# A change to a kernel

A Trainium2 kernel in raw Bass. Each change is traced through the code before it is run; then its result is given, and at the end why.

## The inputs

From the reference program:

~~~python
kernel_name = 'mk_prb_d2_jaxref_r8_62faa0'
~~~

The reference program's inputs, by name, type and shape:

~~~text
L0_attn_encoding: float32 [4, 1024, 128]
L0_attn_R: float32 [128, 128]
L0_ffn_gate_w: float32 [16, 128]
L0_ffn_w_gate: float32 [16, 128, 64]
L0_ffn_w_up: float32 [16, 128, 64]
L0_ffn_w_down: float32 [16, 64, 128]
L0_ffn_ws_gate: float32 [128, 64]
L0_ffn_ws_up: float32 [128, 64]
L0_ffn_ws_down: float32 [64, 128]
L1_attn_w_q: float32 [128, 128]
L1_attn_s_q: float32 []
L1_attn_b_q: float32 [128]
L1_attn_w_k: float32 [128, 128]
L1_attn_s_k: float32 []
L1_attn_b_k: float32 [128]
L1_attn_w_v: float32 [128, 128]
L1_attn_s_v: float32 []
L1_attn_b_v: float32 [128]
L1_attn_w_o: float32 [128, 128]
L1_attn_s_o: float32 []
L1_attn_b_o: float32 [128]
L1_ffn_g1: float32 [128]
L1_ffn_g2: float32 [128]
L1_ffn_w_down: float32 [128, 64]
L1_ffn_wq: float32 [64, 64]
L1_ffn_wk: float32 [64, 64]
L1_ffn_wv: float32 [64, 64]
L1_ffn_w_up: float32 [64, 128]
L1_ffn_router_w: float32 [128, 8]
L1_ffn_w1: float32 [8, 128, 256]
L1_ffn_w2: float32 [8, 256, 128]
L1_ffn_w3: float32 [8, 128, 256]
~~~

## The kernel

This version passes the check below. Parts that the changes do not touch are left out, as marked.

~~~python
from contextlib import ExitStack
import numpy as np
import concourse.bass as bass
from concourse import mybir
F32 = mybir.dt.float32
BF16 = mybir.dt.bfloat16
ALU = mybir.AluOpType
ACT = mybir.ActivationFunctionType
AX_X = mybir.AxisListType.X
P = 128
B, S, D = 4, 1024, 128
T = S // P
HALF = 512
HEADS = 16
PARTS = 3
HD = 8
HF = HD + 1
HDC = 4
HFC = HDC + 1
ROWS = PARTS * PARTS * HF
ROWSC = PARTS * PARTS * HFC
GH = 4
GROUPS = HEADS // GH
GR = GH * PARTS * HF
GRC = GH * PARTS * HFC
CW = P // GH
OC = GH * HF
# ... lines 28 to 30 left out
L = 64
# ... lines 32 to 72 left out
class Steps:
    def __init__(self, eng, sem, base):
        self.eng, self.sem, self.base, self.n = eng, sem, base, 0
    def done(self, ins):
        ins.then_inc(self.sem, 1)
        self.n += 1
    def wait(self):
        self.eng.wait_ge(self.sem, self.base + self.n)
def build(nc, h):
    with ExitStack() as ctx:
# ... lines 83 to 99 left out
        cos = const_f[:, P + OC:P + OC + 2 * T].rearrange("p (t f) -> p t f", f=2)
        sin = const_f[:, P + OC + 2 * T:P + OC + 4 * T].rearrange("p (t f) -> p t f", f=2)
# ... lines 102 to 125 left out
        res = sb("res", S)
        qkv = sb("qkv", 3 * S)
        buf = sb("buf", T * S)
        q_parts = sb("q_parts", T * HEADS * PARTS * HF, BF16)
        k_parts = sb("k_parts", T * HEADS * PARTS * HF, BF16)
# ... lines 131 to 133 left out
        o_sb = sb("o_sb", S)
# ... lines 135 to 138 left out
        rstd_c = sb("rstd_c", T)
# ... lines 140 to 143 left out
        rsum_g = sb("rsum_g", T * GH)
        nmax0 = sb("nmax0", T)
        sum0 = sb("sum0", T)
        rsum = sb("rsum", T)
        routes = sb("routes", T * PARTS * CW, BF16)
        slot = lambda n: buf[:, n * S:(n + 1) * S]
        p0 = [slot(0), slot(1)]
        pT0 = slot(2)
        encR = slot(3)
        sg = [slot(4)[:, 0:HALF], slot(4)[:, HALF:]]
        gu = [slot(5)[:, 0:HALF], slot(5)[:, HALF:]]
        hid = [slot(6)[:, 0:HALF], slot(6)[:, HALF:]]
        yT = slot(7)
        routeT = kT[:, 0:S]
# ... lines 158 to 165 stand in the diff
        heads_out, heads_outT = q_tok, k_tok
        heads_c = v_tok[:, 0:T * L]
        heads_cT = slot(5)[0:L, :]
        xn0 = qT[:, 2 * S:4 * S].bitcast(F32)
        x0 = kT[:, 2 * S:4 * S].bitcast(F32)
        k_rest = slot(7)
        mT = k_tok[:, 0:HALF].bitcast(BF16)
        v_c = k_tok[:, HALF:]
        q_parts_c, k_parts_c = x_b[:].bitcast(BF16), xnT[:].bitcast(BF16)
        PC = T * GROUPS * GRC
        qpc = q_parts_c[:, 0:PC].rearrange("p (n a d) -> p n a d", a=PARTS, d=HFC)
        kpc = k_parts_c[:, 0:PC].rearrange("p (n a d) -> p n a d", a=PARTS, d=HFC)
        q_turn_c, k_turn_c = q_parts[0:GR, 0:S], q_parts[0:GR, S:2 * S]
        qp = q_parts[:].rearrange("p (n a d) -> p n a d", a=PARTS, d=HF)
        kp = k_parts[:].rearrange("p (n a d) -> p n a d", a=PARTS, d=HF)
        heads4 = lambda ap: ap.rearrange("p (t n d) -> p t n d", t=T, d=HD)
        turned4 = turned.rearrange("p (t n d) -> p t n d", t=T, d=HDC)
        v_st = v_ones[:].rearrange("p (k j c) -> p k j c", j=GH, c=CW)
        mp = m_parts[:].rearrange("p (t j a) -> p t j a", a=PARTS, j=GH)
        rt = routes[:].rearrange("p (t a e) -> p t a e", a=PARTS, e=CW)
# ... lines 186 to 192 stand in the diff
        ps = [ctx.enter_context(nc.psum_tensor(f"ps{n}", [P, S], F32)) for n in range(4)]
        names = """first_in weights_in x_in out_stored setup_done var0_ready std0_ready var_ready std_ready
# ... lines 195 to 201 stand in the diff
        s = {n: sem(n) for n in names}
        block = ctx.enter_context(nc.Block())
# ... lines 204 to 210 stand in the diff
        FRONT = LOGITS + 1
        ROUTES = 5
        AHEAD = 10
        FRONT_PS = 3
        Y_BANK, SPREAD_BANK, LOGIT_BANK = 4, 5, 2
        def front_stages(step):
            count = FRONT + ROUTES - AHEAD
            return [AHEAD + k for k in range(count) if k * 2 * C1 // count == step]
        QKV_BANKS = (0, 1, 2, 3, 6, 7)
        QKV_C_BANKS = (2, 3, 6, 7)
        PIECES = [[(j, t, half, lo, min(lo + HALF, (t + 1) * P if causal else S))
                   for j in range(GH) for t in range(T) for half, lo in enumerate(range(0, (t + 1) * P if causal else S, HALF))]
                  for causal in (False, True)]
        UNITS = [[(kc, j, max(kc * P, half * HALF) if causal else half * HALF, (half + 1) * HALF)
                  for kc in range(T) for j in range(GH) for half in range(2) if not (causal and kc * P >= (half + 1) * HALF)]
                 for causal in (False, True)]
        NP, NU = [len(p) for p in PIECES], [len(u) for u in UNITS]
        UNIT_BANKS = (0, 1, 2), (0, 1)
# ... lines 229 to 234 stand in the diff
        def banks_of_units(kind, last):
            return LAST_BANKS if kind == 1 and last else UNIT_BANKS[kind]
        def piece_bank(kind, g, i):
            if kind == 1 and g > 0:
                return bank((PIECE_BANKS + (MORE_BANK,))[i % 3]), 3
            if kind == 1 or i < EARLY:
# ... lines 241 to 245 left out
        def plan(kind, g):
            todo = [[] for _ in range(NU[kind] + 1)]
            def spread(items, lo, hi):
                for k, item in enumerate(items):
                    todo[lo + k * (hi - lo) // len(items)].append(item)
            first, last = (kind, g) == (0, 0), (kind, g) == (1, GROUPS - 1)
            after = kind if g < GROUPS - 1 else 1
            pieces = [] if last else [("piece", i) for i in range(NP[after])]
            end = [("values", 0), ("values", 1), ("outputs", 0), ("outputs", 1)] if not first else []
# ... lines 255 to 273 left out
        def _(sp):
# ... lines 275 to 284 left out
            for n, (dst, src) in enumerate(loads):
                sp.dma_start(dst, src).then_inc(s["first_in" if n < N_FIRST else "weights_in"], 16)
            def store(b):
                sp.wait_ge(s["out_ready"], CREDIT + b + 1)
                sp.dma_start(out_view[bass.ds(b, 1)].rearrange("b p t d -> (b p) t d"),
                             res[:].rearrange("p (t d) -> p t d", d=D)).then_inc(s["out_stored"], 16)
            def max_rows(b):
                for kind, features in enumerate((HF, HFC)):
                    a = 2 * b + kind
                    with sp.Fori(0, GROUPS) as g:
                        sp.wait_ge(s["mt_ready"], a * GROUPS + g + 1)
                        for j in range(GH):
                            rows = slice(features - 1, features + 2 * PARTS * features, PARTS * features)
                            sp.dma_start(qT[rows, bass.ds((g * GH + j) * S, S)], mT[j * PARTS:(j + 1) * PARTS, :]).then_inc(s["m_rows"], 16)
# ... lines 299 to 306 left out
            sp.wait_ge(s["out_stored"], 16 * B + 16)
        @block.gpsimd
        def _(pool):
            with pool.Fori(0, B) as b:
                for kind, (ready, values, hd) in enumerate(((1, v_tok, HD), (2, v_c, HDC))):
                    a = 2 * b + kind
                    with pool.Fori(0, GROUPS) as g:
                        pool.wait_ge(s["left_done"], (2 * b + ready) * 2 * (PARTS - 1))
                        pool.wait_ge(s["pv_done"], CREDIT + (a * GROUPS + g) * T)
                        pool.tensor_copy(v_st[:, :, :, 0:hd], values.rearrange("p (t n) -> p t n", t=T)
                                         [:, :, bass.ds(g * GH * hd, GH * hd)].rearrange("p t (j c) -> p t j c", c=hd)).then_inc(s["v_staged"], 1)
        @block.vector
# ... lines 319 to 326 stand in the diff
            dve.wait_ge(s["max_done"], CREDIT)
            dve.wait_ge(s["pv_done"], CREDIT)
            dve.memset(rt[:, :, 0, E0:E0 + 1], 1.0).then_inc(s["setup_done"], 1)
            dve.memset(v_st[:, :, :, HD:HF], 1.0).then_inc(s["setup_done"], 1)
            dve.wait_ge(s["first_in"], 16 * N_FIRST)
            def tiles(ap):
                return ap.rearrange("p (t c) -> p t c", t=T)
            def half_statistics(st, src, half):
                for t in range(half * T // 2, (half + 1) * T // 2):
                    st.done(dve.bn_stats(stats[:, 6 * t:6 * t + 6], src[:, t * D:(t + 1) * D]))
            def statistics(st, src):
                half_statistics(st, src, 0)
                half_statistics(st, src, 1)
                join_statistics(st)
            def join_statistics(st):
                st.wait()
                even, odd = field[:, :, 1], field[:, :, 4]
                st.done(dve.tensor_tensor(means, even, odd, ALU.add))
                st.done(dve.tensor_tensor(apart, even, odd, ALU.subtract))
                st.done(dve.tensor_tensor(variances, field[:, :, 2], field[:, :, 5], ALU.add))
                st.wait()
                st.done(dve.tensor_scalar(means, means, 0.5, None, ALU.mult))
                st.done(dve.scalar_tensor_tensor(apart, apart, 0.25, apart, ALU.mult, ALU.mult))
                st.wait()
                st.done(dve.scalar_tensor_tensor(variances, variances, 1.0 / D, apart, ALU.mult, ALU.add))
                st.wait()
            field = stats[:].rearrange("p (t k) -> p t k", k=6)
            means, variances, apart = (mv[:, n * T:(n + 1) * T] for n in range(3))
            def inverse_deviation(st, root_done, count, dst=rstd):
                dve.wait_ge(s[root_done], count)
                st.done(dve.reciprocal(dst[:], var[:]))
                st.wait()
            def variance(st, done):
                join_statistics(st)
                dve.tensor_scalar(var[:], variances, EPS, None, ALU.add).then_inc(s[done], 1)
# ... lines 362 to 367 left out
            def top2(st, score, experts, rev, scale, eps, steps=range(ROUTES)):
                n = T * experts
                view = lambda k: small[:, k * T * E0:k * T * E0 + n].rearrange("p (t e) -> p t e", e=experts)
                eq, key, hot1, left = view(2), view(3), view(4), view(5)
# ... lines 372 to 374 left out
                def best(src, value):
                    st.done(dve.tensor_reduce(value, src, AX_X, ALU.max))
                    st.wait()
                    st.done(dve.tensor_tensor(eq, src, wide(value), ALU.is_equal))
                    st.wait()
                    st.done(dve.tensor_tensor(key, eq, order, ALU.mult))
                def first_of_equals(hot):
                    st.done(dve.tensor_reduce(col(4), key, AX_X, ALU.max))
                    st.wait()
                    st.done(dve.tensor_tensor(hot, key, wide(col(4)), ALU.is_equal))
                for step in steps:
                    st.wait()
                    if step == 0:
                        best(score, col(2))
                    elif step == 1:
                        first_of_equals(hot1)
                        st.wait()
# ... lines 392 to 394 left out
                    elif step == 3:
                        first_of_equals(eq)
                        st.wait()
                        st.done(dve.tensor_tensor(hot1, hot1, eq, ALU.add))
                        st.done(dve.scalar_tensor_tensor(col(5), col(2), eps, col(3), ALU.add, ALU.add))
                        st.wait()
                        st.done(dve.tensor_tensor(key, hot1, score, ALU.mult))
                        st.done(dve.reciprocal(col(6), col(5)))
                    else:
                        st.done(dve.scalar_tensor_tensor(left, key, scale, wide(col(6)), ALU.mult, ALU.mult))
                        st.wait()
                        for part in range(PARTS):
# ... lines 407 to 412 left out
                            st.wait()
                            st.done(dve.tensor_tensor(left, left, dst, ALU.subtract))
                            st.wait()
            def mixture(b, base, chunks, hid_rows, beside=None, first_half=None):
                route_steps = steps_of_routes(beside) if beside is not None else None
                for n in range(2 * chunks):
# ... lines 419 to 421 left out
                    dve.tensor_tensor(gu[n % 2][0:m, :], sg[n % 2][0:m, :], ps[n % 2][0:m, HALF:], ALU.mult).then_inc(s["gu_ready"], 1)
# ... lines 423 to 426 left out
                    dve.tensor_tensor(hid[n % 2][0:m, :], gu[n % 2][0:m, :], bank(SPREAD_BANK)[0:m, :], ALU.mult).then_inc(s["hid_ready"], 1)
# ... lines 428 to 434 left out
            def front(b, stage):
# ... lines 436 to 449 left out
                elif TILES <= stage < LOGITS and part == 2:
                    dve.wait_ge(s["p0_ready"], b * T + t + 1)
                    st.done(dve.reciprocal(rsum[:, t:t + 1], sum0[:, t:t + 1]))
                    st.wait()
                    dve.wait_ge(s["o0_psum"], b * T + t + 1)
                    dve.scalar_tensor_tensor(x0[:, t * D:(t + 1) * D], ps[FRONT_PS][:, 0:D], rsum[:, t:t + 1],
                                             x_b[:, t * D:(t + 1) * D], ALU.mult, ALU.add).then_inc(s["o0_used"], 1)
            LN_STEPS = 14
            def front_routes(b, step, st):
                e0, score = small[:, 0:T * E0], small[:, T * E0:2 * T * E0]
                if step == 0:
                    dve.wait_ge(s["e_ready"], 2 * b + 1)
                    st.done(dve.tensor_scalar(e0, e0, 1.0, None, ALU.add))
                    st.wait()
# ... lines 464 to 469 left out
            def batch(b, last):
                st = Steps(dve, s["dve_steps"], b * DVE_STEPS)
                def left_of(kind, part):
                    n = 2 * b + kind
                    for u, (src, left, parts) in enumerate(splits(kind)):
                        dve.wait_ge(s["part_done"], 2 * (PARTS * n + part) + u + 1)
                        if part:
                            dve.wait_ge(s["left_done"], 2 * ((PARTS - 1) * n + part - 1) + u + 1)
                        dve.tensor_tensor(left, left if part else src, parts(part), ALU.subtract).then_inc(s["left_done"], 1)
# ... lines 479 to 484 left out
                def maxima(kind, g):
                    G = (2 * b + kind) * GROUPS + g
                    ms = Steps(dve, s["m_steps"], G * M_STEPS)
                    dve.wait_ge(s["max_done"], CREDIT + pieces_before(b, kind, g) + NP[kind])
                    m, r = nm[:, 0], m_rest[:].rearrange("p (t j) -> p t j", j=GH)
                    two = T // 2 if kind == 1 else 0
                    ms.done(dve.tensor_tensor(m[:, two:], m[:, two:], nm[:, 1, two:], ALU.min))
                    ms.wait()
                    ms.done(dve.tensor_copy(mp[:, :, :, 0], m))
                    ms.wait()
                    ms.done(dve.tensor_tensor(r, m, mp[:, :, :, 0], ALU.subtract))
                    ms.wait()
                    ms.done(dve.tensor_copy(mp[:, :, :, 1], r))
                    ms.wait()
                    ms.done(dve.tensor_tensor(r, r, mp[:, :, :, 1], ALU.subtract))
                    ms.wait()
                    assert ms.n == M_STEPS
                    dve.tensor_copy(mp[:, :, :, 2], r).then_inc(s["m_split"], 1)
                    dve.wait_ge(s["mt_psum"], G + 1)
                    dve.tensor_copy(mT[0:MR, :], piece_bank(kind, g, NP[kind])[0][0:MR, :].bitcast(BF16)).then_inc(s["mt_ready"], 1)
                def stack_keys(g, m):
                    dve.wait_ge(s["kc_psum"], (b * GROUPS + g) * TURNS + m + 1)
                    if m == 0:
                        dst, src = k_turn_c, side_bank(g, "k", m)[0:GR, :].bitcast(BF16)
                    else:
# ... lines 510 to 521 stand in the diff
                            stack_keys(how[0], how[1])
                        elif what == "outputs" and how[0] == 1:
                            outputs(G - 1, *((g - 1, kind) if step > 0 else (GROUPS - 1, 0)))
# ... lines 525 to 532 stand in the diff
                        beside(0, g, 1)
                    beside(0, GROUPS - 1, GROUPS - 1)
                    for g in range(GROUPS):
                        beside(1, g, g)
                    if following is not None:
                        front(following, 0)
                        front(following, 1)
                    outputs((2 * b + 2) * GROUPS - 1, GROUPS - 1, 1)
                def outputs(G, g, kind):
                    hd, dst = ((HD, heads_out), (HDC, heads_c))[kind]
                    dve.wait_ge(s["ot_psum"], G + 1)
                    o = bank(SIDE_BANK)[:, 0:T * OC].rearrange("p (t j c) -> p t j c", j=GH, c=HF)
                    inv = rsum_g[:].rearrange("p (t j) -> p t j", j=GH)
                    dve.reciprocal(inv, o[:, :, :, HD]).then_inc(s["rsum_done"], 1)
                    dve.wait_ge(s["rsum_done"], G + 1)
                    dst = tiles(dst)[:, :, bass.ds(g * GH * hd, GH * hd)].rearrange("p t (j d) -> p t j d", d=hd)
                    dve.tensor_tensor(dst, o[:, :, :, 0:hd], inv.unsqueeze(3).to_broadcast([P, T, GH, hd]), ALU.mult).then_inc(s["norm_done"], 1)
                def residual0(half):
                    tok = slice(half * HALF, (half + 1) * HALF)
                    dve.wait_ge(s["ytok_psum"], 3 * b + half + 1)
                    dve.wait_ge(s["o0_used"], b * T + T)
                    st.done(dve.tensor_tensor(x1[:, tok], x0[:, tok], ps[FRONT_PS][:, tok], ALU.add))
                    st.wait()
                    half_statistics(st, x1, half)
                mixture(b, 0, C0, lambda c: P if c < C0 - 1 else M0, first_half=lambda: residual0(0))
                residual0(1)
                variance(st, "var_ready")
                inverse_deviation(st, "std_ready", 3 * b + 1)
                normalise(x1, xn, "tok_ready")
                st.done(dve.tensor_tensor(var[:], rstd[:], rstd[:], ALU.mult))
                st.wait()
                st.done(dve.tensor_tensor(var[:], var[:], variances, ALU.mult))
# ... lines 565 to 570 stand in the diff
                        ins = dve.scalar_tensor_tensor(dst[:, t * D:(t + 1) * D], bank(QKV_BANKS[t % len(QKV_BANKS)])[:, n * D:(n + 1) * D], scale4[:, n:n + 1],
                                                       bias4[:, n * D:(n + 1) * D], ALU.mult, ALU.add)
                    ins.then_inc(s["qkv_used"], 1)
                dve.wait_ge(s["qkv_used"], T * b + T)
                left_of(0, 0)
# ... lines 576 to 610 stand in the diff
                st.wait()
                statistics(st, res)
                st.done(dve.tensor_tensor(var[:], means, means, ALU.mult))
                st.wait()
                dve.scalar_tensor_tensor(var[:], var[:], EPS, variances, ALU.add, ALU.add).then_inc(s["var_ready"], 1)
                if not last:
                    front(b + 1, 7)
                inverse_deviation(st, "std_ready", 3 * b + 3)
                for t in range(T):
                    ins = dve.scalar_tensor_tensor(q_tok[:, t * D:(t + 1) * D], res[:, t * D:(t + 1) * D], rstd[:, t:t + 1], g2[:],
                                                   ALU.mult, ALU.mult)
                    if t % (T // 2) == T // 2 - 1:
                        ins.then_inc(s["tok_ready"], 1)
                st.done(dve.scalar_tensor_tensor(x1[:], ps[2][:], scale4[:, 3:4], x1[:], ALU.mult, ALU.add))
                st.wait()
                st.done(dve.tensor_tensor(tiles(x1[:]), tiles(x1[:]), bias4[:, 3 * D:4 * D].unsqueeze(1).to_broadcast([P, T, D]), ALU.add))
                st.wait()
                st.done(dve.tensor_tensor(x1[:], x1[:], res[:], ALU.add))
                z = small[:, 0:T * E1].rearrange("p (t e) -> p t e", e=E1)
                prob = small[:, T * E0:T * E0 + T * E1].rearrange("p (t e) -> p t e", e=E1)
                wide1 = lambda c: c.unsqueeze(2).to_broadcast([P, T, E1])
# ... lines 632 to 634 left out
                st.wait()
                dve.tensor_tensor(z, logits, wide1(tops[:, 0:T]), ALU.subtract).then_inc(s["shift1_ready"], 1)
                dve.wait_ge(s["e_ready"], 2 * b + 2)
                st.done(dve.tensor_reduce(tops[:, T:2 * T], z, AX_X, ALU.add))
                st.wait()
                st.done(dve.reciprocal(tops[:, 0:T], tops[:, T:2 * T]))
                st.wait()
                st.done(dve.tensor_tensor(prob, z, wide1(tops[:, 0:T]), ALU.mult))
                st.wait()
# ... lines 644 to 647 left out
                dve.wait_ge(s["ytok_psum"], 3 * b + 3)
                dve.tensor_tensor(res[:], x1[:], ps[1][:], ALU.add).then_inc(s["out_ready"], 1)
# ... lines 650 to 656 left out
            dve.tensor_scalar(w_down[:], w_down[:], g1[:, 0:1], None, ALU.mult).then_inc(s["setup_done"], 1)
# ... lines 658 to 661 left out
        def _(act):
# ... lines 663 to 695 left out
            def mixture(b, which, base, chunks, hid_rows, beside=None):
                for n in range(2 * chunks):
                    m = hid_rows(n % chunks)
                    act.wait_ge(s["gu_psum"], STEPS * b + base + n + 1)
                    act.activation(sg[n % 2][0:m, :], ps[n % 2][0:m, 0:HALF], ACT.Silu).then_inc(s["sg_ready"], 1)
# ... lines 701 to 708 left out
            def leave(b, which, half):
                act.wait_ge(s["down_done"], STEPS * b + (half + 1) * (C0, C1)[which] + (0, 2 * C0)[which])
                act.activation(yT[:, half * HALF:(half + 1) * HALF], bank(Y_BANK), ACT.Copy).then_inc(s["y_ready"], 1)
            def routes_out(b, n):
                act.wait_ge(s["rt_psum"], 2 * b + n + 1)
                act.activation(routeT[0:PARTS * CW, :], bank(SPREAD_BANK)[0:PARTS * CW, :].bitcast(BF16), ACT.Copy).then_inc(s["rt_ready"], 1)
            def batch(b, last):
                def part_of(kind, part):
                    n = 2 * b + kind
                    if part == 0:
                        act.wait_ge(s[("qkv_used", "turned_ready")[kind]], (b + 1) * (T, 1)[kind])
                    for u, (src, left, parts) in enumerate(splits(kind)):
                        if part:
                            act.wait_ge(s["left_done"], 2 * ((PARTS - 1) * n + part - 1) + u + 1)
                        act.activation(parts(part), left if part else src, ACT.Copy).then_inc(s["part_done"], 1)
                def stacks(g):
                    for n in range(2 + 2 * GH):
                        act.wait_ge(s["stack_psum"], (b * GROUPS + g) * (2 + 2 * GH) + n + 1)
                        src = ps[n % 2 * 2]
                        if n < 2:
                            act.activation((q_turn, k_turn)[n], src[0:GR, 0:HALF].bitcast(BF16), ACT.Copy).then_inc(s["stack_ready"], 1)
                        else:
                            act.activation((qT, kT)[n % 2][:, bass.ds((g * GH + n // 2 - 1) * S, S)], src[:],
                                           ACT.Copy).then_inc(s["stack_ready"], 1)
                def stack_queries(g, m):
                    act.wait_ge(s["qc_psum"], (b * GROUPS + g) * TURNS + m + 1)
                    if m == 0:
                        dst, src = q_turn_c, side_bank(g, "q", m)[0:GR, :].bitcast(BF16)
                    else:
                        at = g * GH * S + (m - 1) * HALF
                        dst, src = qT[:, at:at + HALF], side_bank(g, "q", m)
                    act.activation(dst, src, ACT.Copy).then_inc(s["qc_ready"], 1)
                def outputs(G):
                    act.wait_ge(s["pv_done"], CREDIT + (G + 1) * T)
                    act.activation(o_sb[:], ps[2][:], ACT.Copy).then_inc(s["o_evac"], 1)
                def group(kind, g, step):
                    G = (2 * b + kind) * GROUPS + g
                    first = (b * GROUPS + g) * NU[kind]
                    todo = plan(kind, step)
                    banks = banks_of_units(kind, step == GROUPS - 1)
                    for i, (kc, j, lo, hi) in enumerate(UNITS[kind]):
                        for what, *how in todo[i]:
                            if what == "stack" and how[2] == "q":
# ... lines 752 to 757 stand in the diff
                        if j == 0:
                            act.wait_ge(s["pv_done"], CREDIT + G * T + kc - 1)
                        act.activation(slot(kc % 2 * GH + j)[:, lo:hi], bank(banks[i % len(banks)])[:, 0:hi - lo], ACT.Exp,
                                       scale=SCALES[kind]).then_inc(s[P_READY[kind]], 1)
                SCALES = float(1.0 / np.sqrt(np.float32(HD))), float(1.0 / np.sqrt(np.float32(HDC)))
                def attentions():
# ... lines 764 to 771 left out
                root(b, 0)
                root(b, 1)
                evacuate(b, 0, xnT)
                act.wait_ge(s["ct_psum"], b + 1)
                act.activation(cT[0:L, :], ps[2][0:L, :], ACT.Copy).then_inc(s["ct_ready"], 1)
                for part in range(PARTS):
# ... lines 778 to 784 stand in the diff
                if not last:
                    front(b + 1, 2)
                    front(b + 1, 3)
                evacuate(b, 2, heads_cT, L)
                if not last:
                    front(b + 1, 4)
# ... lines 791 to 806 left out
        def _(pe):
# ... lines 808 to 858 left out
            def mixture(b, which, base, chunks, hid_rows, wg, wu, wd, spread, xT, beside=None):
                def down(n):
                    half, c = n // chunks, n % chunks
                    m = hid_rows(c)
                    if c == 0 and half == 1:
                        pe.wait_ge(s["y_ready"], 4 * b + 2 * which + 1)
# ... lines 865 to 867 left out
                def back(first, end):
                    pe.wait_ge(s["y_ready"], 4 * b + 2 * which + end * 2 // T)
                    for t in range(first, end):
                        ins = pe.transpose(ps[(FRONT_PS, 1)[which]][:, t * P:(t + 1) * P], yT[:, t * P:(t + 1) * P], ident_f)
                    ins.then_inc(s["ytok_psum"], 1)
                for n in range(2 * chunks):
# ... lines 874 to 876 left out
                    if n == 1 and which == 0:
                        pe.wait_ge(s["out_ready"], CREDIT + b)
                    pe.matmul(ps[n % 2][0:m, 0:HALF], wg[:, c * P:c * P + m], xT[:, tok], start=True, stop=True)
                    pe.matmul(ps[n % 2][0:m, HALF:], wu[:, c * P:c * P + m], xT[:, tok], start=True, stop=True).then_inc(s["gu_psum"], 1)
# ... lines 881 to 887 left out
                    pe.matmul(bank(SPREAD_BANK)[0:m, :], spread(c, m), routeT[0:PARTS * CW, tok], start=True, stop=True).then_inc(s["spread_psum"], 1)
# ... lines 889 to 892 left out
            def batch(b, last):
# ... lines 894 to 898 left out
                def stacks(g, n):
                    pe.wait_ge(s["stack_ready"], (b * GROUPS + g) * (2 + 2 * GH) + n - 1 + CREDIT)
# ... lines 901 to 909 left out
                def stacks_c(g, m, side):
                    count = (b * GROUPS + g) * TURNS + m
                    late = 1 if g == 0 and m >= 2 else 0
                    if side == "q":
                        if m >= 1 or g >= 1:
                            pe.wait_ge(s["qc_ready"], count - late)
                        if g >= 1:
                            pe.wait_ge(s["kc_ready"], count + CREDIT)
                        parts, pick, turned_parts, done = q_parts_c, pick_qc, q_turn_c, "qc_psum"
                    else:
                        if g >= 1:
                            pe.wait_ge(s["qc_ready"], count + 1)
                        else:
                            pe.wait_ge(s["kc_ready"], count - late + CREDIT)
# ... lines 924 to 933 left out
                def piece(kind, g, i):
# ... lines 935 to 937 left out
                    if i >= gone and not (kind == 0 and i == EARLY):
                        pe.wait_ge(s["max_done"], CREDIT + pieces_before(b, kind, g) + i - gone + 1)
# ... lines 940 to 971 left out
                def outputs(G, half):
                    if half == 0:
                        pe.wait_ge(s["norm_done"], CREDIT + G)
# ... lines 975 to 979 left out
                def group(kind, g, step):
# ... lines 981 to 985 left out
                    for i in range(NU[kind] + 1):
                        if i == 1:
                            pe.wait_ge(s["m_rows"], 16 * GH * (G + 1))
                            if (kind, step) == (0, GROUPS - 1):
                                pe.wait_ge(s["qc_ready"], b * GROUPS * TURNS + TURNS)
                                pe.wait_ge(s["kc_ready"], b * GROUPS * TURNS + TURNS + CREDIT)
# ... lines 992 to 996 left out
                        for what, *how in todo[i]:
                            if what == "values":
                                values(*before, T - 1, how[0])
                            elif what == "outputs":
                                outputs(G - 1, how[0])
                            elif what == "stack":
                                if how[1:] == [0, "q"] and how[0] > 0:
                                    pe.wait_ge(s["norm_done"], CREDIT + G)
                                if how == [0, 1, "k"]:
                                    pe.wait_ge(s["mt_ready"], G + 1)
                                stacks_c(*how)
                            elif what == "piece":
                                if how[0] == 0:
                                    pe.wait_ge(s["mt_ready"], G + 1)
                                if how[0] == 0 and after == 1:
                                    pe.wait_ge(s["qc_ready"], (b * GROUPS + later + 1) * TURNS)
                                    pe.wait_ge(s["kc_ready"], (b * GROUPS + later + 1) * TURNS + CREDIT)
                                if how[0] == EARLY and after == 0 and step > 0:
                                    pe.wait_ge(s["norm_done"], CREDIT + G)
                                piece(after, later, how[0])
                            else:
                                maxima(after, later)
                def attentions():
                    pe.wait_ge(s["part_done"], 2 * PARTS * (2 * b + 1))
                    each = 2 + 2 * GH
# ... lines 1022 to 1028 stand in the diff
                            pe.wait_ge(s["stack_ready"], CREDIT + b * GROUPS * each + 2 * j + 4)
                        piece(0, 0, i)
                        while out - 8 < (GROUPS * each - 8) * (i + 1) // NP[0]:
                            stacks(out // each, out % each)
# ... lines 1033 to 1042 stand in the diff
                    values(1, GROUPS - 1, T - 1, 0)
                    values(1, GROUPS - 1, T - 1, 1)
                mixture(b, 0, 0, C0, lambda c: P if c < C0 - 1 else M0, wg0, wu0, wd0,
                        lambda c, m: sel0[0:PARTS * CW, c * P:c * P + m], xnT)
                def turned_tile(n, t):
                    if t % (T // 2) == 0:
                        pe.wait_ge(s["tokT_ready"], 8 * b + 2 * n + t * 2 // T + 1)
                turn(xn, ready="tok_ready", count=4 * b)
                for t in range(T):
                    if t < 2:
                        pe.wait_ge(s["tokT_ready"], 8 * b + t + 1)
                    if t >= len(QKV_BANKS):
                        pe.wait_ge(s["qkv_used"], T * b + t - len(QKV_BANKS) + 1)
                    pe.matmul(bank(QKV_BANKS[t % len(QKV_BANKS)])[:, 0:3 * D], xnT[:, t * P:(t + 1) * P], wqkv[:], start=True, stop=True).then_inc(s["qkv_psum"], 1)
                    if t == 1:
                        for half in range(2):
                            ins = pe.matmul(ps[2][0:L, half * HALF:(half + 1) * HALF], w_down[:], xnT[:, half * HALF:(half + 1) * HALF],
                                            start=True, stop=True)
                        ins.then_inc(s["ct_psum"], 1)
                pe.wait_ge(s["ct_ready"], b + 1)
                pe.wait_ge(s["qkv_used"], T * b + T)
                for t in range(T):
                    ins = pe.matmul(bank(QKV_C_BANKS[t // 2])[:, t % 2 * 3 * L:(t % 2 + 1) * 3 * L], cT[0:L, t * P:(t + 1) * P], wqkv1[0:L, :],
                                    start=True, stop=True)
                ins.then_inc(s["qkv_c_psum"], 1)
# ... lines 1068 to 1079 left out
                pe.wait_ge(s["norm_done"], CREDIT + (2 * b + 2) * GROUPS)
# ... lines 1081 to 1140 left out
~~~

## The check

Each version is built for the chip and then run in the instruction-level simulator with its race detector on. The run must end, and the outputs must be finite and agree with the reference within bounds. A version can fail by a data race, a semaphore race, a deadlock, NaN or inf, wrong values, a read of memory that it has not written, or a refusal by the build. The simulator fills memory that was never written with NaN and refuses most reads of bytes that still belong to an earlier tile. The race detector takes semaphore waits and drains, with what follows from them, as order. Queue order serves between TensorE's matmuls and transposes, except in the row-tile case below; on another engine it does not order a compute instruction's write after an earlier compute instruction's read, whatever the distance. It also counts as data races, when nothing orders them, two engines on one PSUM bank and 32-partition quadrant, reads included; two matmuls from different row tiles of one tiling mode into one bank and quadrant; and two Pool instructions in which different Q7 cores both read or both write the same 16 partitions, the cores being counted from each operand's start partition. A wait on an engine's compute instruction covers its earlier compute instructions. Most reads of SBUF or PSUM bytes last written under another tensor's name are refused, padding included.

## Change 1, to the kernel above

~~~diff
--- before.py
+++ after.py
@@ -158,8 +158,10 @@
         tT = qT[:, 0:2 * S].bitcast(F32)
         rest = slot(0)
         small = slot(1)[:, 0:6 * T * E0]
-        spin_a, spin_b = slot(1), slot(2)
-        cT, qk_c, turned = slot(3), slot(4), slot(5)
+        cT, qk_c = slot(3), res[:]
+        parts_room, parts_room_k = q_parts[:].bitcast(F32), k_parts[:].bitcast(F32)
+        turned, rest_c = parts_room[:, 0:S], parts_room[:, S:S + T * HEADS * HDC]
+        spin_a, spin_b, k_rest_c = (parts_room_k[:, n * HALF:(n + 1) * HALF] for n in range(3))
         q_turn = slot(6)[0:GR, 0:HALF].bitcast(BF16)
         k_turn = slot(6)[0:GR, HALF:].bitcast(BF16)
         q_tok, k_tok, v_tok = (qkv[:, n * S:(n + 1) * S] for n in range(3))
@@ -186,7 +188,8 @@
         def splits(kind):
             hd = (HD, HDC)[kind]
             sources = (heads4(q_tok), heads4(k_tok)) if kind == 0 else (turned4[:, :, 0:HEADS, :], turned4[:, :, HEADS:, :])
-            left = [ap[:, 0:HEADS * T * hd].rearrange("p (t n d) -> p t n d", t=T, d=hd) for ap in (rest, k_rest)]
+            left = [ap[:, 0:HEADS * T * hd].rearrange("p (t n d) -> p t n d", t=T, d=hd)
+                    for ap in ((rest, k_rest), (rest_c, k_rest_c))[kind]]
             parts = [lambda part, to=to: to[:, :, part, 0:hd].rearrange("p (t n) d -> p t n d", t=T)
                      for to in ((qp, kp), (qpc, kpc))[kind]]
             return list(zip(sources, left, parts))
@@ -195,7 +198,7 @@
         x_norm_ready xT_psum xT_ready tok_ready tokT_psum tokT_ready
         encr_psum encr_ready s0_psum max0_ready p0_ready pt_psum pt_ready o0_psum o0_used
         logit_psum shift1_ready e_ready route_ready rt_psum rt_ready gu_psum spread_psum sg_ready gu_ready hid_ready down_done
-        y_ready ytok_psum out_ready qkv_psum qkv_used ct_psum ct_ready qkv_c_psum turned_ready part_done left_done
+        y_ready ytok_psum out_ready qkv_psum qkv_used ct_psum ct_ready qkv_c_psum qkv_c_used turned_ready part_done left_done
         stack_psum stack_ready qc_psum qc_ready kc_psum kc_ready
         s_psum max_done m_steps m_split mt_psum mt_ready m_rows st_psum st_psum_causal p_ready p_ready_causal pv_done o_evac ot_psum
         norm_done v_staged proj_psum dve_steps front_steps rsum_done""".split()
@@ -204,7 +207,7 @@
         N_FIRST = 4
         N_WEIGHTS = 17
         CREDIT = 2
-        DVE_STEPS = 91
+        DVE_STEPS = 92
         FRONT_STEPS = 45
         M_STEPS = 5
         TURN_X, ENCODE, TILES, LOGITS = 2, 3, 4, 4 + 3 * T
@@ -229,6 +232,7 @@
         PIECE_BANKS, MORE_BANK = (6, 7), 2
         LAST_BANKS = (0, 1, 2) + PIECE_BANKS
         SIDE_BANK = 3
+        CAUSAL_FROM, CAUSAL_LEFT, CAUSAL_PARTS = 12, (44, 56), (34, 46, 60)
         PRELUDE, EARLY = 10, 12
         def bank(n):
             return ps[n // 2][:, n % 2 * HALF:(n % 2 + 1) * HALF]
@@ -319,8 +323,8 @@
         def _(dve):
             dve.memset(v_ones[:], 0.0).then_inc(s["max_done"], CREDIT)
             dve.memset(routes[:], 0.0).then_inc(s["pv_done"], CREDIT)
-            dve.memset(kp[:, :, 1:, HD:HF], 0.0).then_inc(s["norm_done"], CREDIT)
-            dve.memset(kp[:, :, 0, HD:HF], 1.0).then_inc(s["kc_ready"], CREDIT)
+            dve.memset(rsum_g[:], 0.0).then_inc(s["norm_done"], CREDIT)
+            dve.memset(rsum[:], 0.0).then_inc(s["kc_ready"], CREDIT)
             dve.memset(nmax0[:], 0.0).then_inc(s["out_ready"], CREDIT)
             dve.memset(tops[:, 0:T], 0.0).then_inc(s["out_stored"], 16)
             dve.memset(tops[:, T:], 0.0).then_inc(s["stack_ready"], CREDIT)
@@ -510,12 +514,47 @@
                         at = g * GH * S + (m - 1) * HALF
                         dst, src = kT[:, at:at + HALF], side_bank(g, "k", m)
                     dve.tensor_scalar(dst, src, 1.0, None, ALU.mult).then_inc(s["kc_ready"], 1)
+                def rotate(step):
+                    pairs = qk_c.rearrange("p (t n f two) -> p t n f two", t=T, n=2 * HEADS, two=2)
+                    turned_pairs = turned.rearrange("p (t n f two) -> p t n f two", t=T, n=2 * HEADS, two=2)
+                    left4 = spin_a.rearrange("p (t n f) -> p t n f", t=T, f=2)
+                    right4 = spin_b.rearrange("p (t n f) -> p t n f", t=T, f=2)
+                    over = lambda c: c.unsqueeze(2).to_broadcast([P, T, 2 * HEADS, 2])
+                    out_half, what = divmod(step, 3)
+                    first, second, op = ((cos, sin, ALU.subtract), (sin, cos, ALU.add))[out_half]
+                    st.wait()
+                    if what == 0:
+                        st.done(dve.tensor_tensor(left4, pairs[:, :, :, :, 0], over(first), ALU.mult))
+                    elif what == 1:
+                        st.done(dve.tensor_tensor(right4, pairs[:, :, :, :, 1], over(second), ALU.mult))
+                    else:
+                        ins = dve.tensor_tensor(turned_pairs[:, :, :, :, out_half], left4, right4, op)
+                        if out_half == 0:
+                            st.done(ins)
+                        else:
+                            ins.then_inc(s["turned_ready"], 1)
+                def causal_constants():
+                    dve.wait_ge(s["stack_ready"], CREDIT + (b + 1) * GROUPS * (2 + 2 * GH))
+                    st.done(dve.memset(qpc[:, :, :, HDC:HFC], 0.0))
+                    st.done(dve.memset(q_parts_c[:, PC:PC + GR - GRC], 0.0))
+                    st.done(dve.memset(k_parts_c[:, PC:PC + GR - GRC], 0.0))
+                    st.done(dve.memset(kpc[:, :, 0, HDC:HFC], 1.0))
+                    st.done(dve.memset(kpc[:, :, 1:, HDC:HFC], 0.0))
+                def prepare_causal(i):
+                    if i == CAUSAL_FROM:
+                        causal_constants()
+                    elif CAUSAL_FROM < i <= CAUSAL_FROM + 18 and (i - CAUSAL_FROM) % 3 == 0:
+                        rotate((i - CAUSAL_FROM) // 3 - 1)
+                    elif i in CAUSAL_LEFT:
+                        left_of(1, CAUSAL_LEFT.index(i))
                 def beside(kind, g, step):
                     G = (2 * b + kind) * GROUPS + g
                     after, later = (kind, g + 1) if step < GROUPS - 1 else (1, 0)
                     for what, *how in sum(plan(kind, step), []):
                         if what == "piece":
                             piece(after, later, how[0])
+                            if (kind, step) == (0, 0):
+                                prepare_causal(how[0])
                         elif what == "maxima":
                             maxima(after, later)
                         elif what == "stack" and how[2] == "k":
@@ -525,8 +564,6 @@
                 def attentions(following):
                     for i in range(NP[0]):
                         piece(0, 0, i)
-                        if i in (8, 28):
-                            left_of(1, (8, 28).index(i))
                     maxima(0, 0)
                     beside(0, 0, 0)
                     with dve.Fori(1, GROUPS - 1) as g:
@@ -565,6 +602,8 @@
                 st.wait()
                 dve.tensor_scalar(var[:], var[:], EPS, None, ALU.add).then_inc(s["var_ready"], 1)
                 st.done(dve.memset(qp[:, :, :, HD:HF], 0.0))
+                st.done(dve.memset(kp[:, :, 1:, HD:HF], 0.0))
+                st.done(dve.memset(kp[:, :, 0, HD:HF], 1.0))
                 for t in range(T):
                     dve.wait_ge(s["qkv_psum"], T * b + t + 1)
                     for n, dst in enumerate((q_tok, k_tok, v_tok)):
@@ -576,35 +615,19 @@
                 left_of(0, 1)
                 inverse_deviation(st, "std_ready", 3 * b + 2, rstd_c)
                 dve.wait_ge(s["qkv_c_psum"], b + 1)
-                st.done(dve.memset(qpc[:, :, :, HDC:HFC], 0.0))
-                st.done(dve.memset(q_parts_c[:, PC:PC + GR - GRC], 0.0))
-                st.done(dve.memset(k_parts_c[:, PC:PC + GR - GRC], 0.0))
-                st.done(dve.memset(kpc[:, :, 0, HDC:HFC], 1.0))
-                st.done(dve.memset(kpc[:, :, 1:, HDC:HFC], 0.0))
+                dve.wait_ge(s["out_stored"], 16 * b + 16)
                 for t in range(T):
                     src = bank(QKV_C_BANKS[t // 2])[:, t % 2 * 3 * L:(t % 2 + 1) * 3 * L]
                     st.done(dve.tensor_scalar(qk_c[:, t * 2 * L:(t + 1) * 2 * L], src[:, 0:2 * L], rstd_c[:, t:t + 1], None, ALU.mult))
-                    st.done(dve.tensor_scalar(v_c[:, t * L:(t + 1) * L], src[:, 2 * L:3 * L], rstd_c[:, t:t + 1], None, ALU.mult))
-                st.wait()
-                pairs = qk_c.rearrange("p (t n f two) -> p t n f two", t=T, n=2 * HEADS, two=2)
-                turned_pairs = turned.rearrange("p (t n f two) -> p t n f two", t=T, n=2 * HEADS, two=2)
-                left4 = spin_a[:, 0:S // 2].rearrange("p (t n f) -> p t n f", t=T, f=2)
-                right4 = spin_b[:, 0:S // 2].rearrange("p (t n f) -> p t n f", t=T, f=2)
-                over = lambda c: c.unsqueeze(2).to_broadcast([P, T, 2 * HEADS, 2])
-                for out_half, (first, second, op) in enumerate(((cos, sin, ALU.subtract), (sin, cos, ALU.add))):
-                    st.done(dve.tensor_tensor(left4, pairs[:, :, :, :, 0], over(first), ALU.mult))
-                    st.done(dve.tensor_tensor(right4, pairs[:, :, :, :, 1], over(second), ALU.mult))
-                    st.wait()
-                    ins = dve.tensor_tensor(turned_pairs[:, :, :, :, out_half], left4, right4, op)
-                    if out_half == 0:
+                    ins = dve.tensor_scalar(v_c[:, t * L:(t + 1) * L], src[:, 2 * L:3 * L], rstd_c[:, t:t + 1], None, ALU.mult)
+                    if t < T - 1:
                         st.done(ins)
-                        st.wait()
-                ins.then_inc(s["turned_ready"], 1)
+                    else:
+                        ins.then_inc(s["qkv_c_used"], 1)
                 attentions(None if last else b + 1)
                 if not last:
                     front(b + 1, 4)
                 dve.wait_ge(s["proj_psum"], 2 * b + 2)
-                dve.wait_ge(s["out_stored"], 16 * b + 16)
                 st.done(dve.tensor_tensor(res[:], xn[:], ps[1][:], ALU.add))
                 if not last:
                     front(b + 1, 6)
@@ -752,6 +775,8 @@
                                 stack_queries(how[0], how[1])
                             elif what == "outputs" and how[0] == 0:
                                 outputs(G - 1)
+                        if (kind, step) == (0, 0) and i in CAUSAL_PARTS:
+                            part_of(1, CAUSAL_PARTS.index(i))
                         act.wait_ge(s[ST_PSUM[kind]], first + i + 1)
                         if (kind, step, i) == (1, GROUPS - 1, NU[1] // 3) and not last:
                             front(b + 1, 1)
@@ -778,7 +803,6 @@
                     part_of(0, part)
                 stacks(0)
                 for g in range(1, GROUPS):
-                    part_of(1, g - 1)
                     stacks(g)
                 attentions()
                 evacuate(b, 1, heads_outT)
@@ -1022,7 +1046,7 @@
                     out = 8
                     for n in range(out):
                         stacks(0, n)
-                    pe.wait_ge(s["turned_ready"], b + 1)
+                    pe.wait_ge(s["qkv_c_used"], b + 1)
                     for i in range(NP[0]):
                         j = PIECES[0][i][0]
                         if i == 0 or PIECES[0][i - 1][0] < j:
@@ -1033,10 +1057,10 @@
                             out += 1
                     maxima(0, 0)
                     pe.wait_ge(s["stack_ready"], CREDIT + (b + 1) * GROUPS * each)
-                    pe.wait_ge(s["part_done"], 2 * PARTS * (2 * b + 2))
                     group(0, 0, 0)
                     with pe.Fori(1, GROUPS - 1) as g:
                         group(0, g, 1)
+                    pe.wait_ge(s["part_done"], 2 * PARTS * (2 * b + 2))
                     group(0, GROUPS - 1, GROUPS - 1)
                     for g in range(GROUPS):
                         group(1, g, g)
~~~

### Trace

1. Hunks in order.
 - Views: `qk_c` moves from slot 4 to `res`. `turned` and `rest_c` move into `q_parts`. `spin_a`, `spin_b` and `k_rest_c` move into `k_parts`.
 - `splits(1)` uses `rest_c, k_rest_c`.
 - There is a new semaphore `qkv_c_used`, DVE_STEPS goes 91 to 92, and the CAUSAL_* constants are added.
 - The credit memsets for `norm_done` and `kc_ready` now target `rsum_g` and `rsum`.
 - Vector: `rotate`, `causal_constants` and `prepare_causal` run inside `beside(0, 0, 0)`. The `left_of(1, ..)` calls at pieces 8 and 28 go.
 - The `kp` constants are written per batch, the `out_stored` wait moves earlier, and the last `v_c` write increments `qkv_c_used`.
 - Scalar: `part_of(1, ..)` moves to units 34, 46 and 60 of group (0,0).
 - Tensor: the `turned_ready` wait becomes `qkv_c_used`, and the `part_done` wait moves to just before the last kind 0 group.

2. Do the views fit? `q_parts` has 8*16*3*9 = 3456 bf16, or 1728 fp32. `turned` takes 0:1024 and `rest_c` 1024:1536. In `k_parts` three pieces of 512 end at 1536. Each spin needs T*32*2 = 512, each left T*16*4 = 512, and `turned` T*32*4 = 1024. All fit, and no storage is added.

3. DVE_STEPS. Two `kp` memsets are added through `st.done`, and the last `v_c` write leaves `st`. The five causal memsets and five counted rotation steps are moved, not added. The net is +1, so 92 agrees. `beside(0, 0, 0)` lies outside the `Fori`, so the static count holds.

4. Could `turned` or the spins overwrite `q_parts`/`k_parts` while TensorE still transposes them? At piece 12 `causal_constants` waits for `stack_ready` at CREDIT + (b+1)*4*10. Batch 0 needs 42, which is every stack evacuated, so every transpose of both tensors is complete. The first rotation is at piece 15. That wait closes it. TensorE emits all 40 stacks during `piece(0, 0, i)`, so the wait does not depend on group (0,0).

5. Rotation for b=0: pieces 15, 18, 21, 24, 27, 30 give steps 0 to 5. Each starts with `st.wait()`, so step 2 sees both products, step 3 rewrites `left4` only after step 2 has read it, and step 5 follows step 4. Step 5 increments `turned_ready` to 1, and ScalarE's `part_of(1, 0)` waits for (b+1)*1 = 1. The constants in `qpc`/`kpc` precede this on the same engine and the wait covers them.

6. The residuals. `left_of(1, 0)` at piece 44 has n = 1 and waits for `part_done` 7 and 8. Six come from kind 0 and two from unit 34. At unit 46 `part_of(1, 1)` waits for `left_done` 5 and 6, where kind 0 gave 4. At piece 56 `left_of(1, 1)` waits for `part_done` 9, 10 and `left_done` 5, 6. Unit 60 waits for `left_done` 7 and 8. The counts agree, and VectorE's read of its own `turned` is ordered through ScalarE's `turned_ready` and `part_done`.

7. Does ScalarE stopped at unit 34 hold back piece 30? Unit banks are (0, 1, 2), so TensorE can run a few units past ScalarE, with `todo` items issued on the way. NP[0] = 4*8*2 = 64 and NU[0] = 8*4*2 = 64. `spread` gives about one piece per unit, so piece 30 should be issued ahead of unit 34. Likewise 44 before 46 and 56 before 60. The exact bounds are in left-out lines of `plan`. On the printed constants the chain moves forward, but this has the least slack.

8. `q_turn_c` and `k_turn_c` are `q_parts[0:GR, 0:2S]` in bf16, exactly fp32 columns 0:1024, the bytes of `turned`. Can a turn land before `turned` is read? TensorE waits for `part_done` 2*3*(2b+2) = 12 before `group(0, GROUPS - 1, ..)`. Twelve means `part_of(1, 2)` is complete, and it waited for the last left, itself after the first left's read of `turned`. ScalarE and VectorE write the turn only after `qc_psum`/`kc_psum` from TensorE. Group 0 stacks cannot sit in the repeated `Fori` body, and the wait at i == 1 of the last kind 0 group for `qc_ready` of TURNS places them at its start. The placement itself is left out; on that reading the wait closes it.

9. Slots 0 to 7 receive Exp results in group (0,0), which would destroy `qk_c`, `turned` or `rest` in `buf`. The new homes avoid all of them. `cT` stays in slot 3, and its TensorE reads precede `qkv_c_psum`, before any unit.

10. `res` as `qk_c`: the store of batch b-1 must be finished. `dve.wait_ge(s["out_stored"], 16 * b + 16)` now precedes the write; for b=1 it is 32, the credit plus one store. Could it hang? Store b-1 needs only `out_ready` CREDIT + b, incremented at the end of batch b-1. It would hang if SP put `max_rows(b)` ahead of store b-1; SP's loop is left out, and nothing printed suggests that order. The final rotate read of `res` precedes `res = xn + ps[1]`, with step 5's `st.wait()` between.

11. `kp` constants. The spins and `k_rest_c` destroy them, and each batch now rewrites part 0 to 1.0 and the others to 0.0 before `qkv_used`. ScalarE's `part_of(0, 0)` waits for `qkv_used`, TensorE for `part_done`, so the transposes see them. Against batch b-1, ScalarE's reads of `k_rest_c` ended before `part_done` 12, which TensorE waited for before the `kc_psum` that VectorE took. The order exists.

12. PSUM: banks 2, 3, 6 and 7 are read by the sixteen `tensor_scalar`s. `qkv_c_used` sits on the last, and TensorE waits for b+1 before its first piece. This replaces what `turned_ready` gave. Pool reads `v_c` only after `left_done` (2b+2)*4, later VectorE work than the `v_c` writes.

13. The memsets of `rsum_g` and `rsum` keep the credits at 2. Both are rewritten much later, after `st.wait()`s on subsequent VectorE instructions, which cover them. Operand shapes and engines of the rotation match before; all are fp32 in SBUF, which VectorE may read and write.

14. Weighing: no fault is found in the printed lines. Remaining doubt is the pacing of pieces against units 34, 46 and 60, and SP's store position. The riskiest new access is `turned` in bytes shared with `q_turn_c`/`k_turn_c`. It is closed by `pe.wait_ge(s["part_done"], 2 * PARTS * (2 * b + 2))` before the last group and by the `stack_ready` wait in `causal_constants`. The forecast is a pass.

Verdict before the run: it passes the check (chance of passing: 80 in 100).

### Result

The version passed the check.

## Why change 1 passed

A near version produced NaN or inf:

~~~text
NonfiniteError: ps2 has 16 nan elements, 0.014467592592592591%
~~~

From that version to this one:

~~~diff
--- before.py
+++ after.py
@@ -208,5 +208,5 @@
         N_WEIGHTS = 17
         CREDIT = 2
-        DVE_STEPS = 90
+        DVE_STEPS = 92
         FRONT_STEPS = 45
         M_STEPS = 5
@@ -324,6 +324,6 @@
             dve.memset(v_ones[:], 0.0).then_inc(s["max_done"], CREDIT)
             dve.memset(routes[:], 0.0).then_inc(s["pv_done"], CREDIT)
-            dve.memset(kp[:, :, 1:, HD:HF], 0.0).then_inc(s["norm_done"], CREDIT)
-            dve.memset(kp[:, :, 0, HD:HF], 1.0).then_inc(s["kc_ready"], CREDIT)
+            dve.memset(rsum_g[:], 0.0).then_inc(s["norm_done"], CREDIT)
+            dve.memset(rsum[:], 0.0).then_inc(s["kc_ready"], CREDIT)
             dve.memset(nmax0[:], 0.0).then_inc(s["out_ready"], CREDIT)
             dve.memset(tops[:, 0:T], 0.0).then_inc(s["out_stored"], 16)
@@ -603,4 +603,6 @@
                 dve.tensor_scalar(var[:], var[:], EPS, None, ALU.add).then_inc(s["var_ready"], 1)
                 st.done(dve.memset(qp[:, :, :, HD:HF], 0.0))
+                st.done(dve.memset(kp[:, :, 1:, HD:HF], 0.0))
+                st.done(dve.memset(kp[:, :, 0, HD:HF], 1.0))
                 for t in range(T):
                     dve.wait_ge(s["qkv_psum"], T * b + t + 1)
~~~

The easiest place to break is `k_parts`. `spin_a`, `spin_b` and `k_rest_c` now cover its first 1536 of 1728 fp32 columns, and with them most of the constant columns `kp[:, :, :, HD:HF]`, which the part copies (`0:hd`) never rewrite. What keeps the version right is the pair of per-batch writes before `qkv_used`: `memset(kp[:, :, 1:, HD:HF], 0.0)` and `memset(kp[:, :, 0, HD:HF], 1.0)`.

The near version wrote these constants only once, at setup. Batch 0 uses them intact; the rotation then leaves fp32 data there, and batch 1 would transpose halves of fp32 words as bf16 keys, some of which read as NaN.

The message fits. 16 elements at 0.014467592592592591% make 110592 = 108 × 1024, the shape of `src[0:GR, 0:HALF].bitcast(BF16)`. In `stacks`, `ps[n % 2 * 2]` is `ps[2]` at n = 1, the copy into `k_turn`. So the reader is likely that evacuation of transposed keys, in a batch after the first; the message names neither instruction nor batch.

The deciding rule comes from the code: constants in a buffer reused as scratch must be rewritten each batch. In the older kernel the scratch lay in `buf`, so the setup values survived. Moving the setup credits to `rsum_g` and `rsum` keeps their counts.

On a chip. No chip run of this version is shown, and a pass in the simulator leaves that open.

The trace in hindsight. The forecast was right. Step 11 decided it: it saw that "The spins and k_rest_c destroy them" and closed this with the per-batch rewrite, ordered through `qkv_used` and `part_done`. The near version's run confirms that risk, although step 14 ranked the bytes shared by `turned` and `q_turn_c`/`k_turn_c` as riskiest.

Step 4 is off in one detail: TensorE issues the first 8 of the 40 stacks before `piece(0, 0, 0)`, and only the other 32 among the pieces. Recounted: 42 for `stack_ready`, 7 to 10 and 12 for `part_done`, 5 to 8 for `left_done`, and 32 for `out_stored` at b = 1.

Step 7 rested on the left-out body of `plan`, step 8 on the unseen placement of the group 0 turns, and step 10 on SP's unseen loop. The pass settles, for the simulator, the pacing at units 34, 46 and 60 and the doubt about a hang on the store.

To carry over. When scratch is moved into a buffer that also holds constants written once at setup, check that every loop trip rewrites those constants after the scratch use and before their next reader, since the first trip alone will look right.
